# Group-normalised attention with residual, then two batch-normalised sign-weight convolution layers

A Trainium2 kernel in raw Bass, and a series of changes to it. Each change is traced through the code, then its result is given.

A prologue computes the group-norm statistics and bounds, and `attention` then walks two batches, two head pairs each, in eight query blocks of 512 columns against 32 key tiles. The tensor engine forms projections, the products for the row maxima, scores and value products in PSUM. ScalarE evacuates PSUM, while VectorE and GpSimd reduce maxima, sum the tiles of the rotating buffer `prob`, normalise, and add the residual. The result goes to a DRAM scratch tensor by DMA, and `convolutions` reads it back for two batch-normalised layers with sign weights. Each engine has its own instruction stream; counting semaphores order them, many counted per block `it` or per tile `it * KT + kt`.

## The inputs

The reference program's inputs, by name, type and shape:

~~~text
x: float32 [2, 256, 64, 64]
L0_conv_gn_weight: float32 [256]
L0_conv_gn_bias: float32 [256]
L0_conv_qkv_weight: float32 [768, 256]
L0_conv_qkv_bias: float32 [768]
L0_conv_proj_weight: float32 [256, 256]
L0_conv_proj_bias: float32 [256]
L1_conv_gamma0: float32 [256]
L1_conv_beta0: float32 [256]
L1_conv_w0: float32 [256, 256, 3, 3]
L1_conv_gamma1: float32 [256]
L1_conv_beta1: float32 [256]
L1_conv_w1: float32 [256, 256, 3, 3]
~~~

## The kernel

This version passes the check below. Parts that the changes do not touch are left out, as marked.

~~~python
from contextlib import ExitStack
import numpy as np
import concourse.bass as bass
from concourse import mybir
ALU = mybir.AluOpType
ACT = mybir.ActivationFunctionType
F32 = mybir.dt.float32
F16 = mybir.dt.float16
AX = mybir.AxisListType
RMAX = bass.bass_isa.ReduceOp.max
P = 128
B, C, H, W = 2, 256, 64, 64
CB = C // P
HEADS = 4
HD = C // HEADS
GROUPS = 32
N = H * W
TB = 512
NB = N // TB
KT = N // P
QT = TB // P
UNITS = QT * NB
PBUF = 6
TAPS = 9
PW = W + 2
CR = 2 * TB // W
CT = CR * W
BLOCKS = H // CR
EPS = 1e-5
GN_EPS = BN_EPS = EPS
SHIFT = 32768.0
RANGE = 4096.0
GN_MAX = float(np.sqrt(C // GROUPS * N))
BN_MAX = float(np.sqrt(B * N))
GW, GB, QKVB, PB, BN0, BN1 = 0, 2, 4, 10, 12, 16
NPAR = 20
IDENT, GAVG, MASK = 0, P, 2 * P
NCONST = 2 * P + TB
BLOCKS_A = 2 * B * NB
XS = 4
HS = 3
XRANGE = 64.0
PER_BATCH = 2 * (NB - XS) + NB
LEAD = 3
LAG = 3
SUMS_AT = LAG
OUTPUT_AT = LAG - 1
NEGATE_AT = KT - 1 - LEAD
HALF_AT = KT - 4
ROWS_AT = KT - 2
def units_of(qb, kt):
    at = (qb + 1) * UNITS + kt + LEAD
    return [(at // UNITS, at % UNITS)] if at < NB * UNITS else []
def values_after(first, kt):
    if first:
        return [0] if kt == LAG - 1 else [kt - LAG] if kt > LAG else []
    if kt == LAG:
        return []
    return [kt - LAG] if kt < LAG else [kt - LAG - 1] if kt < KT - 1 else [kt - LAG - 1, kt - LAG]
def first_units(kb):
    return [(0, t * NB + kb) for t in range(QT)]
AHEAD = [(1, u) for u in range(LEAD)]
FIRST_UNITS = [unit for kb in range(NB) for unit in first_units(kb)]
STAGE_UNITS = FIRST_UNITS + AHEAD
VISITS = ([(2, 2, 1, 2, 2)] + [(0, 0, 1, 2, 2)] * 3 + [(0, 0, 0, 2, 2)] * 2 +
          [(0, 0, 0, 0, 2), (0, 0, 0, 0, 1)])
STAGE_ROWS = 2
def visit_units(step, visit):
    start = sum(map(sum, VISITS[:step])) + sum(VISITS[step][:visit])
    return STAGE_UNITS[start:start + VISITS[step][visit]]
def raw_load(b, hp, n):
    return b * PER_BATCH + hp * (NB - XS) + n - XS
def residual_load(b, n):
    return b * PER_BATCH + 2 * (NB - XS) + n
def unit_places():
    order = list(STAGE_UNITS)
    for qb in range(NB):
        for kt in range(KT):
            order += units_of(qb, kt)
    return {unit: i for i, unit in enumerate(order)}
PLACE = unit_places()
PAIR_UNITS = NB * UNITS
assert len(PLACE) == PAIR_UNITS
DVE_HALVES = [12, 13, 14, 16, 17, 18, 20, 21, 22, 23, 24, 25, 26]
LAST_HALVES = list(range(2, KT))
NP = 8
DIVIDE_AT = {LAG + 1 + part: part for part in range(NP)}
PS = TB // NP
SPLIT_AT = 16
LAST_BANKS = (5, 1, 2, 0)
def score_bank(it, kt, h):
    if it % NB == NB - 1:
        return LAST_BANKS[(2 * kt + h) % 4]
    return (2 * (it % NB * KT + kt) + h) % 3
def banks_free(it, kt):
    def user(i):
        return score_bank(it // NB * NB + i // (2 * KT), i // 2 % KT, i % 2)
    i = 2 * (it % NB * KT + kt)
    wanted = (user(i), user(i + 1))
    before = [j + 1 for j in range(max(i - 8, 0), i) if user(j) in wanted]
    return 2 * KT * (it // NB * NB) + max(before) if before else 0
def halves(it):
    return LAST_HALVES if it % NB == NB - 1 else DVE_HALVES
def sums_left(it):
    return it % (2 * NB) != 0
def halves_until(it, kt):
    return sum(len(halves(i)) for i in range(it)) + sum(t <= kt for t in halves(it))
class Shared:
    pass
def build(nc, x, qkv_t, proj_t, w0_t, w1_t, par_d, const_d, out):
    x1_d = nc.dram_tensor("x1_scratch", (B, CB, P, N), F32, kind="Internal").ap()
    with ExitStack() as top:
        def sem(name):
            return top.enter_context(nc.semaphore(name))
        def sb(stack, name, shape, dt=F32):
            return stack.enter_context(nc.sbuf_tensor(name, shape, dt))
        ps = top.enter_context(nc.psum_tensor("ps", [P, 8, TB], F32))
# ... lines 118 to 136 left out
        qk_bias = sb(top, "qk_bias", [P, 4])
        proj_bias = sb(top, "proj_bias", [P, CB])
        bn_st = sb(top, "bn_st", [P, CB, B * NB, 6])
        xt = sb(top, "xt", [P, 2, CB, TB])
        x_used = sem("x_used")
        x_in = [sem("x_in0"), sem("x_in1")]
        y_out = [sem("y_out0"), sem("y_out1")]
        pv_done = sem("pv_done")
        w_staged = sem("w_staged")
        wf_in, sign_done, wsum_ready = sem("wf_in"), sem("sign_done"), sem("wsum_ready")
        wmid_step = sem("wmid_step")
        g = Shared()
        g.ps, g.ps_s, g.ps_max, g.ps_o, g.ps_misc, g.par, g.const = ps, ps_s, ps_max, ps_o, ps_misc, par, const
# ... lines 150 to 153 left out
        g.wscale = wscale
        g.x_used, g.x_in, g.pv_done = x_used, x_in, pv_done
        with ExitStack() as first:
            g.own = [slice(0, HD), slice(HD, P)]
            g.shift = sb(first, "shift", [P, P], F16)
            g.m_rows = sb(first, "m_rows", [P, 2, TB], F16)
            g.wst = sb(first, "wst", [P, CB, 3, P])
            g.y32 = sb(first, "y32", [P, 2, 2, TB])
            g.xn = sb(first, "xn", [P, XS, CB, TB])
            g.xn_in = [sem(f"xn_in{s}") for s in range(XS)]
            prologue(nc, x, qkv_t, proj_t, w0_t, par_d, const_d, g)
            attention(nc, x, qkv_t, w0_t, x1_d, g)
        convolutions(nc, x1_d, w1_t, out, g)
def middle_weights(nc, pool, g, signs, wmid, l, c):
    pool.wait_ge(g.sign_done, l * CB + c + 1)
    g0, g1, g2 = (signs[:, c, 3 * i:3 * (i + 1), :] for i in range(3))
    plus, minus = wmid[:, c, 0], wmid[:, c, 1]
    base = (l * CB + c) * 3
    nc.gpsimd.tensor_tensor(minus, g0, g2, ALU.add).then_inc(g.wmid_step, 1)
    pool.wait_ge(g.wmid_step, base + 1)
    nc.gpsimd.tensor_tensor(plus, minus, g1, ALU.add).then_inc(g.wmid_step, 1)
    pool.wait_ge(g.wmid_step, base + 2)
    nc.gpsimd.tensor_tensor(minus, minus, g1, ALU.subtract).then_inc(g.wmid_step, 1)
def sign_weights(nc, act, g, signs, layer, c):
    act.wait_ge(g.wf_in, 16 * (c + (layer * CB + 1)))
    nc.scalar.activation(signs[:, bass.ds(c, 1)].rearrange("p c t o -> p (c t o)"), g.wf[:],
                         ACT.Sign).then_inc(g.sign_done, 1)
    act.wait_ge(g.sign_done, c + (layer * CB + 1))
    nc.scalar.activation(g.wf[:], g.wf[:], ACT.Abs,
                         accum_out=g.wsum[:, layer, bass.ds(c, 1)]).then_inc(g.wsum_ready, 1)
def prologue(nc, x, qkv_t, proj_t, w0_t, par_d, const_d, g):
    par, const, ones = g.par, g.const, g.ones
    with ExitStack() as ctx:
        def sem(name):
            return ctx.enter_context(nc.semaphore(name))
        def sb(name, shape, dt=F32):
            return ctx.enter_context(nc.sbuf_tensor(name, shape, dt))
# ... lines 191 to 217 left out
        @block.sync
        def _(sp):
            for i in range(B * CB):
                sp.dma_start(xf[:, i, :], x[i // CB, i % CB]).then_inc(xf_in[i], 16)
            for s in range(XS):
                sp.dma_start(g.xn[:, s], x[0, :, :, s * TB:(s + 1) * TB].rearrange("c p n -> p c n")).then_inc(
                    g.xn_in[s], 16)
                if s == 1:
                    sp.dma_start(g.wst[:].rearrange("p c j o -> p (c j o)"), qkv_t[0]).then_inc(g.w_staged, 16)
            sp.dma_start(g.wf[:], w0_t[0]).then_inc(g.wf_in, 16)
        @block.scalar
        def _(act):
# ... lines 230 to 232 left out
            act.dma_start(g.proj_w[:], proj_t.rearrange("c p o -> p c o")).then_inc(proj_in, 16)
            act.dma_start(const[:], const_d).then_inc(const_in, 16)
            act.wait_ge(wq_in, 16)
            nc.scalar.activation(wq_abs[:], wq[:], ACT.Abs).then_inc(wq_abs_ready, 1)
# ... lines 237 to 240 left out
        @block.gpsimd
        def _(pool):
            nc.gpsimd.memset(ones[:], 1.0).then_inc(pool_set, 1)
            pool.wait_ge(pool_set, 1)
            nc.gpsimd.memset(g.m_rows[:], 0.0).then_inc(pool_set, 1)
            nc.gpsimd.memset(g.shift[:], 0.0).then_inc(pool_set, 1)
            pool.wait_ge(pool_set, 3)
            for h in range(2):
                s0 = g.own[h].start
                nc.gpsimd.memset(g.shift[s0:s0 + QT, :], SHIFT).then_inc(pool_set, 1)
            pool.wait_ge(pool_set, 5)
            pool.wait_ge(loc_ready, 1)
            nc.gpsimd.partition_all_reduce(g.bound[:], loc[:], P, RMAX).then_inc(bound_ready, 1)
        @block.tensor
        def _(pe):
            mm = nc.tensor.matmul
            pe.wait_ge(wq_abs_ready, 1)
# ... lines 258 to 271 left out
            mm(g.ps[:, 1, 0:2 * B * CB], const[:, GAVG:GAVG + P], mv[:].rearrange("p a b -> p (a b)"),
               start=True, stop=True).then_inc(gmean_mm, 1)
            pe.wait_ge(dev_ready, 1)
            mm(g.ps[:, 2, 0:B * CB], const[:, GAVG:GAVG + P], dev[:], start=True, stop=True).then_inc(gdev_mm, 1)
            pe.sem_inc(g.pv_done, 1)
        @block.vector
        def _(dve):
            steps = [0]
            def step(ins):
                steps[0] += 1
                ins.then_inc(small, 1)
                dve.wait_ge(small, steps[0])
# ... lines 284 to 295 left out
            def stats(i):
                dve.wait_ge(xf_in[i], 16)
                for n in range(NB):
                    last = v.bn_stats(gn_st[:, i, n, :], xf[:, i, n * TB:(n + 1) * TB])
                step(last)
                return v.bn_aggr(mv[:, i, :], gn_st[:, i].rearrange("p n s -> p (n s)"))
# ... lines 302 to 307 left out
            step(v.tensor_reduce(loc[:, 0:2], qkb[:].rearrange("p (j h) -> p j h", j=2), AX.X, ALU.max))
            v.tensor_reduce(loc[:, 2:4], cbound[:], AX.X, ALU.max).then_inc(loc_ready, 1)
            dve.wait_ge(gmean_mm, 1)
            step(v.tensor_copy(mvg[:].rearrange("p a b -> p (a b)"), g.ps[:, 1, 0:2 * B * CB]))
            step(v.tensor_tensor(tmp[:], mv[:, :, 0], mvg[:, :, 0], ALU.subtract))
            v.tensor_tensor(dev[:], tmp[:], tmp[:], ALU.mult).then_inc(dev_ready, 1)
            dve.wait_ge(bound_ready, 1)
            step(v.tensor_scalar(g.bound[:], g.bound[:], 1e-6, None, ALU.max))
# ... lines 316 to 325 left out
            v.scalar_tensor_tensor(out=var[:], in0=g.ps[:, 2, 0:B * CB], scalar=GN_EPS, in1=mvg[:, :, 1],
                                   op0=ALU.add, op1=ALU.add).then_inc(var_ready, 1)
            dve.wait_ge(std_ready, 1)
            step(v.reciprocal(var[:], std[:]))
# ... lines 330 to 332 left out
                step(v.tensor_tensor(tmp[:, s], mvg[:, s, 0], g.gn_a[:, s], ALU.mult))
                step(v.tensor_tensor(g.gn_b[:, s], par[:, GB:GB + 2], tmp[:, s], ALU.subtract))
                step(v.tensor_tensor(g.gn_a[:, s], g.gn_a[:, s], rx[:], ALU.mult))
                step(v.tensor_tensor(g.gn_b[:, s], g.gn_b[:, s], rx[:], ALU.mult))
            dve.sem_inc(g.x_used, 2)
def attention(nc, x, qkv_t, w0_t, x1_d, g):
    xt, y32, wst, x1t = g.xt, g.y32, g.wst, g.y_tile
    own, xn, shift, m_rows = g.own, g.xn, g.shift, g.m_rows
    ident = g.const[:, IDENT:IDENT + P]
    mask = g.const[:, MASK:MASK + TB].rearrange("p (a n) -> p a n", a=QT)
    with ExitStack() as ctx:
        def sem(name):
            return ctx.enter_context(nc.semaphore(name))
        def sb(name, shape, dt=F32):
            return ctx.enter_context(nc.sbuf_tensor(name, shape, dt))
        w_hi, w_lo = (sb(n, [P, CB, 2, P], F16) for n in ("w_hi", "w_lo"))
        x_hi, x_lo = (sb(n, [P, HS, CB, TB], F16) for n in ("x_hi", "x_lo"))
        k_hi, k_lo, q_hi, q_lo = (sb(n, [P, N], F16) for n in ("k_hi", "k_lo", "q_hi", "q_lo"))
        vals = sb("vals", [P, KT, P])
        prob = sb("prob", [P, PBUF, 2 * TB])
        acc_pool = sb("acc_pool", [P, 2, 2 * TB])
        half_sum = sb("half_sum", [P, TB])
        o_raw = sb("o_raw", [P, TB])
        o_all = sb("o_all", [P, CB, N])
        m_part = sb("m_part", [P, 2, 2, UNITS])
        m_max = sb("m_max", [P, 2 * QT])
        m_neg = sb("m_neg", [P, 2 * QT], F16)
        ident16 = sb("ident16", [P, P], F16)
        max_pair = [g.ps_max, g.ps[:, 6:8, :]]
        o_upper = g.ps[:, 3, :]
        def acc_dve(it):
            return g.ps[:, 4, :] if it % NB == NB - 1 else g.ps_misc
        xn_ready = [sem(f"xn_ready{c}") for c in range(CB)]
# ... lines 366 to 380 left out
        rec_ready = sem("rec_ready")
        norm_done = sem("norm_done")
        mx_ready, mx_used = sem("mx_ready"), sem("mx_used")
        m_max_done = sem("m_max_done")
        m_neg_ready = sem("m_neg_ready")
        ident_ready = sem("ident_ready")
        m_rows_ready = sem("m_rows_ready")
        m_rows_done = sem("m_rows_done")
        out_ready = sem("out_ready")
        x1_ready = sem("x1_ready")
        x1_used = sem("x1_used")
        block = ctx.enter_context(nc.Block())
        def cols(i, n=TB):
            return bass.ds(i * n, n)
        @block.sync
        def _(sp):
            def load(b, n, i):
                sp.wait_ge(g.x_used, i + 1)
                sp.dma_start(xt[:, n % 2], x[b, :, :, n * TB:(n + 1) * TB].rearrange("c p n -> p c n")).then_inc(
                    g.x_in[n % 2], 16)
            def store(b, n):
                sp.wait_ge(x1_ready, (b * NB + n + 3) * CB)
                sp.dma_start(x1_d[b, :, :, n * TB:(n + 1) * TB].rearrange("c p n -> p c n"), x1t[:, n % 2]).then_inc(
                    g.y_out[n % 2], 16)
            for b in range(B):
                for hp in range(2):
                    pair = b * 2 + hp
                    for n in range(XS, NB):
                        load(b, n, raw_load(b, hp, n))
                    if pair < B * 2 - 1:
                        sp.wait_ge(v_done, (pair + 1) * NB)
                        sp.dma_start(wst[:].rearrange("p c j o -> p (c j o)"),
                                     qkv_t[1 - hp]).then_inc(g.w_staged, 16)
# ... lines 414 to 423 left out
        def _(pool):
            def split_q(it0, kb):
                if kb == 0:
                    pool.wait_ge(g.pv_done, 1 + it0 * KT)
                pool.wait_ge(q_hi_ready, it0 + kb + 1)
                pool.wait_ge(yq_ready, it0 + kb + 1)
                nc.gpsimd.tensor_tensor(q_lo[:, cols(kb)], y32[:, kb % 2, 0], q_hi[:, cols(kb)],
                                        ALU.subtract).then_inc(qlo_done, 1)
            def split_k(it0, kb):
                if kb == 0:
                    pool.wait_ge(g.pv_done, 1 + it0 * KT)
                pool.wait_ge(k_hi_ready, it0 + kb + 1)
                pool.wait_ge(yk_ready, it0 + kb + 1)
                nc.gpsimd.tensor_tensor(k_lo[:, cols(kb)], y32[:, kb % 2, 1], k_hi[:, cols(kb)],
                                        ALU.subtract).then_inc(klo_done, 1)
            def normalize_input(b, hp, n):
# ... lines 440 to 443 left out
                nc.gpsimd.tensor_scalar(xn[:, n % XS, c], xt[:, n % 2, c], g.gn_a[:, b * CB + c:b * CB + c + 1],
                                        g.gn_b[:, b * CB + c:b * CB + c + 1],
                                        ALU.mult, ALU.add).then_inc(xn_ready[c], 1)
                for c in range(CB):
                    pool.wait_ge(xn_ready[c], it0 + n + 1)
                pool.wait_ge(g.x_used, i + 2)
                pool.sem_inc(g.x_used, 1)
            def split_x(it0, n):
                pool.wait_ge(x_hi_ready, (it0 + n + 1) * CB)
                pool.wait_ge(x_lo_ready, (it0 + n) * CB)
                nc.gpsimd.tensor_tensor(x_lo[:, n % HS], xn[:, n % XS], x_hi[:, n % HS],
                                        ALU.subtract).then_inc(x_lo_ready, CB)
            def sums(it):
                acc = acc_pool[:, it % 2]
                for kt in range(KT):
# ... lines 459 to 463 left out
                    if kt == 1:
                        if it >= 2:
                            pool.wait_ge(sum_ready, it - 1)
                        nc.gpsimd.tensor_tensor(acc, prob[:, (n - 1) % PBUF], tile, ALU.add).then_inc(pool_add, 2)
                        continue
                    pool.wait_ge(pool_add, n)
                    part = slice(TB, 2 * TB) if kt in halves(it) else slice(0, 2 * TB)
                    nc.gpsimd.tensor_tensor(acc[:, part], acc[:, part], tile[:, part], ALU.add).then_inc(pool_add, 1)
                pool.wait_ge(pool_add, (it + 1) * KT)
                pool.wait_ge(half_copied, it + 1)
                nc.gpsimd.tensor_tensor(acc[:, 0:TB], acc[:, 0:TB], half_sum[:], ALU.add).then_inc(tot_ready, 1)
            pool.sem_inc(qlo_done, 2)
            pool.sem_inc(klo_done, 2)
            for b in range(B):
                for hp in range(2):
                    pair = b * 2 + hp
                    it0 = pair * NB
# ... lines 481 to 498 left out
        def _(act):
            def evacuate_q(hp, it0, kb):
                act.wait_ge(q_done, it0 + kb + 1)
                nc.scalar.activation(q_hi[:, cols(kb)], g.ps[:, 1], ACT.Identity, bias=g.qk_bias[:, hp:hp + 1]).then_inc(q_hi_ready, 1)
                act.wait_ge(qlo_done, 1 + it0 + kb)
                nc.scalar.activation(y32[:, kb % 2, 0], g.ps[:, 1], ACT.Identity, bias=g.qk_bias[:, hp:hp + 1]).then_inc(yq_ready, 1)
            def evacuate_k(hp, it0, kb):
                act.wait_ge(k_done, it0 + kb + 1)
                nc.scalar.activation(k_hi[:, cols(kb)], g.ps[:, 0], ACT.Identity, bias=g.qk_bias[:, 2 + hp:3 + hp]).then_inc(k_hi_ready, 1)
                act.wait_ge(klo_done, 1 + it0 + kb)
                nc.scalar.activation(y32[:, kb % 2, 1], g.ps[:, 0], ACT.Identity, bias=g.qk_bias[:, 2 + hp:3 + hp]).then_inc(yk_ready, 1)
            def copy_v(it0, kb):
                act.wait_ge(v_done, it0 + kb + 1)
                nc.scalar.activation(vals[:, kb * QT:(kb + 1) * QT, :],
                                     g.ps[:, 2 + kb % 2].rearrange("p (t d) -> p t d", t=QT),
                                     ACT.Copy).then_inc(v_copied, 1)
# ... lines 515 to 543 left out
                    copy_half(it)
                    copy_output(it)
            def copy_half(it):
                act.wait_ge(dve_add, halves_until(it, KT - 1))
                if it:
                    act.wait_ge(tot_ready, it)
                nc.scalar.activation(half_sum[:], acc_dve(it), ACT.Copy).then_inc(half_copied, 1)
            def copy_output(it):
                act.wait_ge(g.pv_done, 1 + (it + 1) * KT)
                act.wait_ge(norm_done, (it + 1) * NP)
                nc.scalar.activation(o_raw[:], g.ps_o, ACT.Copy).then_inc(o_copied, 1)
            def scale_weights(pair, c, j):
                act.wait_ge(g.w_staged, 16 * (pair + 1))
                nc.scalar.activation(wst[:, c, j], wst[:, c, j], ACT.Copy,
                                     scale=g.wscale[:, j, c:c + 1]).then_inc(w_scaled, 1)
            def split_weights(pair):
                act.wait_ge(w_scaled, 3 * CB * (pair + 1))
                nc.scalar.activation(w_hi[:], wst[:, :, 0:2, :], ACT.Copy).then_inc(w_hi_ready, 1)
            def normalize(pair, n, c):
                i = pair // 2 * CB + c
# ... lines 564 to 573 left out
            def split_x(pair, n):
                it0 = pair * NB
                for c in range(CB):
                    act.wait_ge(xn_ready[c], it0 + n + 1)
                if it0 + n >= HS:
                    act.wait_ge(q_done, it0 + n - HS + 1)
                nc.scalar.activation(x_hi[:, n % HS], xn[:, n % XS], ACT.Copy).then_inc(x_hi_ready, CB)
            def split_part(pair, n, c):
                act.wait_ge(xn_ready[c], pair * NB + n + 1)
                nc.scalar.activation(x_hi[:, n % HS, c], xn[:, n % XS, c], ACT.Copy).then_inc(x_hi_ready, 1)
            act.sem_inc(o_copied, 1)
            nc.scalar.activation(ident16[:], ident, ACT.Copy).then_inc(ident_ready, 1)
            for n in range(HS):
                for c in range(CB):
# ... lines 588 to 592 left out
                normalize(0, HS, c)
            for b in range(B):
                for hp in range(2):
                    pair = b * 2 + hp
                    it0 = pair * NB
                    act.wait_ge(g.pv_done, 1 + it0 * KT)
                    for step in range(NB):
                        if step == 0:
                            for n in range(2):
                                evacuate_k(hp, it0, n)
                                evacuate_q(hp, it0, n)
                        if step + HS < NB:
                            split_x(pair, step + HS)
# ... lines 606 to 622 left out
        def _(pe):
# ... lines 624 to 633 left out
            def project_q(it0, kb):
                if it0 + kb:
                    pe.wait_ge(yq_ready, it0 + kb)
                product(g.ps[:, 1], 0, kb).then_inc(q_done, 1)
            def product(into, j, kb):
                for c in range(CB):
                    for w, x_part in ((w_hi, x_hi), (w_hi, x_lo), (w_lo, x_hi)):
                        last = mm(into, w[:, c, j, :], x_part[:, kb % HS, c, :], start=(c == 0 and x_part is x_hi and w is w_hi),
                                  stop=(c == CB - 1 and w is w_lo))
                return last
# ... lines 644 to 654 left out
            def first_maxima(it0, units):
                for unit in units:
                    i = PLACE[unit]
                    if i == 0 and it0:
                        pe.wait_ge(half_copied, it0)
                    if i == 1:
                        pe.wait_ge(o_copied, it0 + 1)
                        pe.wait_ge(norm_done, it0 * NP + (0 if it0 // NB % 2 else NP))
                    pe.wait_ge(q_hi_ready, it0 + unit[0] + 1)
                    pe.wait_ge(k_hi_ready, it0 + unit[1] % NB + 1)
                    pe.wait_ge(mx_used, it0 * UNITS + max(i, 1))
                    maximum(it0, unit, max_pair[i % 2])
            def maximum(it0, unit, into):
                block, u = unit
                t, kb = u // NB, u % NB
                for h in range(2):
                    last = mm(into[:, h], q_hi[own[h], block * TB + t * P:block * TB + (t + 1) * P],
                              k_hi[own[h], kb * TB:(kb + 1) * TB], start=True, stop=True)
                last.then_inc(mx_ready, 1)
            def maxima_of(it0, units):
                for unit in units:
                    block, u = unit
                    t, kb = u // NB, u % NB
                    pe.wait_ge(mx_used, 1 + it0 * UNITS + PLACE[unit])
                    for h in range(2):
                        for side in own:
                            first = block * TB + t * P + side.start
                            last = mm(g.ps_max[side, h], q_hi[own[h], first:first + HD],
                                      k_hi[own[h], kb * TB:(kb + 1) * TB], start=True, stop=True)
                    last.then_inc(mx_ready, 1)
            def max_rows(it, into):
                pe.wait_ge(ident_ready, 1)
                pe.wait_ge(m_neg_ready, it + 1)
                for h in range(2):
                    last = mm(into[h * HD:h * HD + QT, 0:P], m_neg[:, h * QT:(h + 1) * QT], ident16[:],
                              start=True, stop=True)
                last.then_inc(m_rows_ready, 1)
            def column_sums(it):
                pe.wait_ge(tot_ready, it + 1)
                for h in range(2):
                    last = mm(g.ps_misc[own[h], :], g.ones[:, 0:HD], acc_pool[:, it % 2, h * TB:(h + 1) * TB],
                              start=True, stop=True)
                last.then_inc(sum_ready, 1)
            def values(n):
                pe.wait_ge(exp_done, 2 * (n + 1))
                kt = n % KT
                for keys, into in ((own[0], g.ps_o), (own[1], o_upper)):
                    for h in range(2):
                        last = mm(into[own[h], :], vals[keys, kt, own[h]], prob[keys, n % PBUF, h * TB:(h + 1) * TB],
                                  start=(kt == 0), stop=(kt == KT - 1))
                last.then_inc(g.pv_done, 1)
# ... lines 706 to 721 left out
            def query_block(it, qb):
                first, last = qb == 0, qb == NB - 1
                it0 = it - qb
                for kt in range(KT):
                    scores(it, qb, kt)
                    maxima_of(it0, units_of(qb, kt))
                    if kt == ROWS_AT and not last:
                        pe.wait_ge(half_copied, it + 1)
                        max_rows(it + 1, g.ps_misc)
                    if kt == SUMS_AT and sums_left(it):
                        column_sums(it - 1)
                    for old in values_after(first, kt):
                        if old == 0 and first:
                            pe.wait_ge(mx_used, 1 + it0 * UNITS + len(STAGE_UNITS))
                        elif old == 0:
                            pe.wait_ge(o_copied, it + 1)
                            pe.wait_ge(o_summed, it)
                        values(it * KT + old)
                if last:
                    for old in range(KT - LAG, KT):
                        values(it * KT + old)
            def output_projection(b, n2, s, later):
                pe.wait_ge(norm_done, b * (2 * NB * NP) + (2 * NB - later + 1) * NP)
                pe.wait_ge(x1_ready, (b * NB + n2 * 2 + s + 1) * CB)
                if s:
                    pe.wait_ge(o_summed, (b + 1) * 2 * NB)
# ... lines 748 to 787 left out
        def _(dve):
            v = nc.vector
            dve.sem_inc(v_copied, 2)
            dve.sem_inc(norm_done, NP)
            dve.sem_inc(mx_used, 1)
            dve.sem_inc(x1_ready, 2 * CB)
            dve.sem_inc(x1_used, 2 * CB)
            for s in range(2):
                dve.sem_inc(g.y_out[s], 16)
            def maximum(it0, unit, source):
                block, u = unit
                dve.wait_ge(mx_ready, it0 * UNITS + PLACE[unit] + 1)
                v.tensor_reduce(m_part[:, block % 2, :, u], source, AX.X, ALU.max).then_inc(mx_used, 1)
            def maxima_of(it0, units):
                for unit in units:
                    maximum(it0, unit, g.ps_max)
            def scale_weights(pair):
                dve.wait_ge(g.w_staged, 16 * (pair + 1))
                for c in range(CB):
                    for j in range(3):
                        v.tensor_scalar(wst[:, c, j], wst[:, c, j], g.wscale[:, j, c:c + 1], None,
                                        ALU.mult).then_inc(w_scaled, 1)
            def split_weights(pair):
                dve.wait_ge(w_hi_ready, pair + 1)
                v.tensor_tensor(w_lo[:], wst[:, :, 0:2, :], w_hi[:], ALU.subtract).then_inc(w_lo_ready, 1)
            def split_x(pair, n):
                for c in range(CB):
                    split_part(pair, n, c)
            def split_part(pair, n, c):
                dve.wait_ge(x_hi_ready, (pair * NB + n) * CB + c + 1)
                dve.wait_ge(x_lo_ready, (pair * NB + n) * CB + c)
                v.tensor_tensor(x_lo[:, n % HS, c], xn[:, n % XS, c], x_hi[:, n % HS, c],
                                ALU.subtract).then_inc(x_lo_ready, 1)
            def first_maxima(it0, units):
                for unit in units:
                    maximum(it0, unit, max_pair[PLACE[unit] % 2])
            def negate_max(it):
                block = it % NB
                done = max(PLACE[block, u] for u in range(UNITS)) + 1
                dve.wait_ge(mx_used, 1 + (it - block) * UNITS + done)
                v.tensor_reduce(m_max[:], m_part[:, block % 2].rearrange("p h (t k) -> p (h t) k", k=NB), AX.X,
                                ALU.max).then_inc(m_max_done, 1)
                dve.wait_ge(m_max_done, it + 1)
                v.tensor_scalar(m_neg[:], m_max[:], -1.0 / SHIFT, None, ALU.mult).then_inc(m_neg_ready, 1)
            def write_max_rows(it, slot, source):
                dve.wait_ge(m_rows_ready, it + 1)
                v.tensor_tensor(m_rows[:, slot].rearrange("p (a n) -> p a n", a=QT),
                                source[:, 0:P].unsqueeze(1).to_broadcast([P, QT, P]),
                                mask, ALU.mult).then_inc(m_rows_done, 1)
            def invert(it, part):
                if part == 0:
                    dve.wait_ge(sum_ready, it + 1)
                c = slice(part * PS, (part + 1) * PS)
                v.reciprocal(g.ps_misc[:, c], g.ps_misc[:, c]).then_inc(rec_ready, 1)
            def normalize(it, part):
                if part == 0:
# ... lines 844 to 848 left out
                v.tensor_tensor(o_all[:, hp, qb * TB + part * PS:qb * TB + (part + 1) * PS], o_raw[:, c],
                                g.ps_misc[:, c], ALU.mult).then_inc(norm_done, 1)
            def divide(it, part):
                if part:
                    normalize(it, part - 1)
                invert(it, part)
                if part == NP - 1:
                    normalize(it, part)
            def add_half(it, kt):
                if kt not in halves(it):
                    return
                done = halves_until(it, kt)
                dve.wait_ge(exp_done, 2 * (it * KT + kt) + 1)
                tile, acc = prob[:, (it * KT + kt) % PBUF, 0:TB], acc_dve(it)
                if kt == halves(it)[0]:
                    if sums_left(it) and it % NB != NB - 1:
                        dve.wait_ge(norm_done, (it + 1) * NP)
                    v.tensor_copy(acc, tile).then_inc(dve_add, 1)
                else:
                    dve.wait_ge(dve_add, done - 1)
                    v.tensor_tensor(acc, acc, tile, ALU.add).then_inc(dve_add, 1)
            def add_upper(it):
                dve.wait_ge(o_copied, it + 2)
                v.tensor_tensor(o_raw[:], o_raw[:], o_upper, ALU.add).then_inc(o_summed, 1)
            def query_block(it, qb):
                first, last = qb == 0, qb == NB - 1
# ... lines 875 to 891 left out
                        if 0 < i <= HS * CB:
                            split_part((it + 1) // NB, (i - 1) // CB, (i - 1) % CB)
                if last:
                    add_half(it, KT - 1)
                    add_upper(it)
            def residual(b, n2, s):
                nn = b * NB + n2 * 2 + s
                dve.wait_ge(out_ready, nn + 1)
                dve.wait_ge(g.x_in[s], 16 * (residual_load(b, n2 * 2 + s) // 2 + 1))
                dve.wait_ge(g.y_out[s], 16 * (b * (NB // 2) + n2 + 1))
                dve.wait_ge(x1_used, (nn + 1) * CB)
                for m in range(CB):
                    v.scalar_tensor_tensor(out=x1t[:, s, m], in0=g.ps_s[:, s, m],
                                           scalar=g.proj_bias[:, m:m + 1], in1=xt[:, s, m],
                                           op0=ALU.add, op1=ALU.add).then_inc(x1_ready, 1)
                dve.wait_ge(x1_ready, (nn + 3) * CB)
                dve.sem_inc(g.x_used, 1)
            def statistics(b, n2, s):
                nn = b * NB + n2 * 2 + s
                for m in range(CB):
                    v.bn_stats(g.bn_st[:, m, nn, :],
                               x1t[:, s, m]).then_inc(x1_used, 1)
            scale_weights(0)
            split_weights(0)
            for n in range(HS):
                split_x(0, n)
            for b in range(B):
                for hp in range(2):
# ... lines 920 to 934 left out
def convolutions(nc, x1_d, w1_t, out, g):
    with ExitStack() as ctx:
        def sem(name):
            return ctx.enter_context(nc.semaphore(name))
        def sb(name, shape, dt=F32):
            return ctx.enter_context(nc.sbuf_tensor(name, shape, dt))
# ... lines 941 to 977 left out
        def where(k):
            b, q = k // BLOCKS % B, k % BLOCKS
            return b, q, max(q * CR - 1, 0), min((q + 1) * CR + 1, H)
        def slot_rows(k):
            b, q, first, end = where(k)
            return slice(first - (q * CR - 1), end - (q * CR - 1))
        @block.sync
        def _(sp):
            def load_rows(k):
                b, q, first, end = where(k)
                if k >= 2:
                    sp.wait_ge(comb_done, (k - 1) * CB * 4)
                for c in range(CB):
                    sp.dma_start(rows[:, k % 2, c, slot_rows(k), :].rearrange("p r w -> p (r w)"),
                                 x1_d[b, c, :, first * W:end * W]).then_inc(rows_in[k % 2][c], 16)
            def load_weights(c):
                sp.wait_ge(g.wsum_ready, CB + c)
                sp.dma_start(g.wf[:], w1_t[c]).then_inc(g.wf_in, 16)
            def load_residual(k):
                b, q, _, _ = where(k)
                sp.dma_start(res[k % 2], x1_d[b, :, :, q * CT:(q + 1) * CT].rearrange("c p n -> p c n")).then_inc(
                    res_in[k % 2], 16)
            for b in range(B):
                for s in range(2):
                    sp.wait_ge(g.y_out[s], 16 + 16 * (b + 1) * NB // 2)
                for q in range(BLOCKS):
                    load_rows(b * BLOCKS + q)
                    if q == 1:
                        load_weights(b)
            for k in range(2):
                load_residual(k)
            for k in range(B * BLOCKS):
                b, q, _, _ = where(k)
                sp.wait_ge(res_done, (k + 1) * CB)
                sp.dma_start(out[b, :, :, q * CT:(q + 1) * CT].rearrange("c p n -> p c n"), res[k % 2]).then_inc(
                    res_out[k % 2], 16)
                if k + 2 < B * BLOCKS:
                    sp.wait_ge(res_out[k % 2], 16 * (k // 2 + 1))
                    load_residual(k + 2)
            for s in range(2):
                sp.wait_ge(res_out[s], 16 * B * BLOCKS // 2)
        @block.gpsimd
        def _(pool):
            edges = parts[:].rearrange("p s c h k r w -> p (s c h k r) w")
            nc.gpsimd.memset(edges[:, :, 0:1], 0.0).then_inc(border, 1)
            nc.gpsimd.memset(edges[:, :, PW - 1:PW], 0.0).then_inc(border, 1)
            for c in range(CB):
                middle_weights(nc, pool, g, signs1, wmid[1], 1, c)
            for k in range(B * BLOCKS):
                b, q, _, _ = where(k)
                pool.wait_ge(res_in[k % 2], 16 * (k // 2 + 1))
                for m in range(CB):
                    pool.wait_ge(conv_evac, CB + (B * BLOCKS + k) * CB + m + 1)
                    nc.gpsimd.tensor_tensor(res[k % 2][:, m], res[k % 2][:, m], hid[:, m, b, q * CT:(q + 1) * CT],
                                            ALU.add).then_inc(res_done, 1)
        @block.scalar
        def _(act):
# ... lines 1035 to 1045 left out
            def split_hi(k, blocks=range(CB)):
                if k >= 2:
                    act.wait_ge(conv_ready, (k - 1) * CB)
                for c in blocks:
                    for pos in range(4):
                        act.wait_ge(comb_done, (k * CB + c) * 4 + pos + 1)
                        nc.scalar.activation(parts[:, k % 2, c, 0, pos, :, 1:W + 1], comb[:, c, pos],
                                             ACT.Copy).then_inc(hi_done, 1)
            def half(l, k):
                for m in range(CB):
                    act.wait_ge(conv_ready, k * CB + m + 1)
                    act.wait_ge(mid_done, k * CB + m + 1)
                    nc.scalar.activation(half1[:, m], g.ps[:, 4 * m + 1, :], ACT.Copy,
                                         scale=cs[:, l, 1:2]).then_inc(half_done, 1)
# ... lines 1060 to 1080 left out
            def weights(l, c, pos, dx):
                if pos in (1, 2):
                    return wmid[l][:, c, pos - 1, dx]
                return signs[l][:, c, (0 if pos == 0 else 6) + dx]
# ... lines 1085 to 1115 left out
        def _(dve):
            v = nc.vector
            steps = [0]
            def step(ins):
                steps[0] += 1
                ins.then_inc(small, 1)
                dve.wait_ge(small, steps[0])
# ... lines 1123 to 1134 left out
            def layer_scale(l):
                dve.wait_ge(wsum_mm, l + 1)
                step(v.tensor_scalar(wmean[:], g.ps[:, 7, 0:1], 1.0 / (C * C * TAPS * RANGE), None, ALU.mult))
                step(v.tensor_tensor(cs[:, l, 0:1], wmean[:], g.bound[:, 2 + l:3 + l], ALU.mult))
                for i, f in ((1, 0.5), (2, -0.5), (3, -1.0)):
                    last = v.tensor_scalar(cs[:, l, i:i + 1], cs[:, l, 0:1], f, None, ALU.mult)
                last.then_inc(scale_ready, 1)
                dve.wait_ge(scale_ready, l + 1)
            def lo_part(k, c, pos):
                dve.wait_ge(hi_done, (k * CB + c) * 4 + pos + 1)
                hi, lo = (parts[:, k % 2, c, h, pos, :, 1:W + 1] for h in range(2))
                v.tensor_tensor(lo, comb[:, c, pos], hi, ALU.subtract).then_inc(lo_done, 1)
# ... lines 1147 to 1187 left out
                    if l == 0:
                        for j in range(2):
                            n = q * 2 + j
                            v.bn_stats(g.bn_st[:, m, b * NB + n, :],
                                       hid[:, m, b, n * TB:(n + 1) * TB]).then_inc(stats_done, 1)
            dve.sem_inc(mid_done, CB)
            for l in range(2):
                if l:
                    dve.wait_ge(stats_done, B * NB * CB)
                batch_norm(l)
                k0, k1 = l * B * BLOCKS, (l + 1) * B * BLOCKS
                for k in range(k0, k1 + 1):
                    if k < k1:
# ... lines 1201 to 1205 left out
def constants():
    c = np.zeros((P, NCONST), np.float32)
    c[:, IDENT:IDENT + P] = np.eye(P)
    size = C // GROUPS
    c[:, GAVG:GAVG + P] = np.kron(np.eye(P // size), np.ones((size, size))) / size
    for t in range(QT):
        c[[t, HD + t], MASK + t * P:MASK + (t + 1) * P] = 1.0
    return c
def columns(*vectors):
    return np.ascontiguousarray(np.concatenate([np.asarray(v).reshape(-1, P) for v in vectors]).T)
def kernel(**inputs):
    import concourse.bacc as bacc
    from concourse.bass_utils import run_bass_kernel_spmd
# ... lines 1219 to 1231 left out
    args = [nc.dram_tensor(f"in_{k}", v.shape, F32, kind="ExternalInput").ap() for k, v in arrays.items()]
    args.append(nc.dram_tensor("out_y", (B, CB, P, N), F32, kind="ExternalOutput").ap())
# ... lines 1234 to 1237 left out
~~~

## The check

Each version is built for the chip and then run in the instruction-level simulator with its race detector on. The run must end, and the outputs must be finite and agree with the reference within bounds. A version can fail by a data race (a PSUM bank conflict among them), a semaphore race, a deadlock, NaN or inf, wrong values, a read of memory that it has not written, or a refusal by the build. The simulator fills memory that was never written with NaN and refuses most reads of bytes that still belong to an earlier tile.

## Change 1, to the kernel above

This one passes the check and is taken as given; later changes start from it.

~~~diff
--- before.py
+++ after.py
@@ -20,7 +20,7 @@
 KT = N // P
 QT = TB // P
 UNITS = QT * NB
-PBUF = 6
+PBUF = 7
 TAPS = 9
 PW = W + 2
 CR = 2 * TB // W
@@ -35,14 +35,14 @@
 GW, GB, QKVB, PB, BN0, BN1 = 0, 2, 4, 10, 12, 16
 NPAR = 20
 IDENT, GAVG, MASK = 0, P, 2 * P
-NCONST = 2 * P + TB
+NCONST = 2 * P + QT
 BLOCKS_A = 2 * B * NB
 XS = 4
 HS = 3
 XRANGE = 64.0
 PER_BATCH = 2 * (NB - XS) + NB
 LEAD = 3
-LAG = 3
+LAG = 4
 SUMS_AT = LAG
 OUTPUT_AT = LAG - 1
 NEGATE_AT = KT - 1 - LEAD
@@ -81,7 +81,7 @@
 PLACE = unit_places()
 PAIR_UNITS = NB * UNITS
 assert len(PLACE) == PAIR_UNITS
-DVE_HALVES = [12, 13, 14, 16, 17, 18, 20, 21, 22, 23, 24, 25, 26]
+DVE_HALVES = list(range(13, 27))
 LAST_HALVES = list(range(2, KT))
 NP = 8
 DIVIDE_AT = {LAG + 1 + part: part for part in range(NP)}
@@ -339,7 +339,7 @@
     xt, y32, wst, x1t = g.xt, g.y32, g.wst, g.y_tile
     own, xn, shift, m_rows = g.own, g.xn, g.shift, g.m_rows
     ident = g.const[:, IDENT:IDENT + P]
-    mask = g.const[:, MASK:MASK + TB].rearrange("p (a n) -> p a n", a=QT)
+    mask = g.const[:, MASK:MASK + QT].unsqueeze(2).to_broadcast([P, QT, P])
     with ExitStack() as ctx:
         def sem(name):
             return ctx.enter_context(nc.semaphore(name))
@@ -351,7 +351,7 @@
         vals = sb("vals", [P, KT, P])
         prob = sb("prob", [P, PBUF, 2 * TB])
         acc_pool = sb("acc_pool", [P, 2, 2 * TB])
-        half_sum = sb("half_sum", [P, TB])
+        half_sum = g.y_tile[:, 1, CB - 1]
         o_raw = sb("o_raw", [P, TB])
         o_all = sb("o_all", [P, CB, N])
         m_part = sb("m_part", [P, 2, 2, UNITS])
@@ -547,7 +547,8 @@
                 act.wait_ge(dve_add, halves_until(it, KT - 1))
                 if it:
                     act.wait_ge(tot_ready, it)
-                nc.scalar.activation(half_sum[:], acc_dve(it), ACT.Copy).then_inc(half_copied, 1)
+                act.wait_ge(g.y_out[1], 16 + 16 * (it // (2 * NB)) * (NB // 2))
+                nc.scalar.activation(half_sum, acc_dve(it), ACT.Copy).then_inc(half_copied, 1)
             def copy_output(it):
                 act.wait_ge(g.pv_done, 1 + (it + 1) * KT)
                 act.wait_ge(norm_done, (it + 1) * NP)
@@ -900,6 +901,8 @@
                 dve.wait_ge(g.x_in[s], 16 * (residual_load(b, n2 * 2 + s) // 2 + 1))
                 dve.wait_ge(g.y_out[s], 16 * (b * (NB // 2) + n2 + 1))
                 dve.wait_ge(x1_used, (nn + 1) * CB)
+                if s:
+                    dve.wait_ge(tot_ready, (b + 1) * 2 * NB)
                 for m in range(CB):
                     v.scalar_tensor_tensor(out=x1t[:, s, m], in0=g.ps_s[:, s, m],
                                            scalar=g.proj_bias[:, m:m + 1], in1=xt[:, s, m],
@@ -1209,7 +1212,7 @@
     size = C // GROUPS
     c[:, GAVG:GAVG + P] = np.kron(np.eye(P // size), np.ones((size, size))) / size
     for t in range(QT):
-        c[[t, HD + t], MASK + t * P:MASK + (t + 1) * P] = 1.0
+        c[[t, HD + t], MASK + t] = 1.0
     return c
 def columns(*vectors):
     return np.ascontiguousarray(np.concatenate([np.asarray(v).reshape(-1, P) for v in vectors]).T)
~~~

## Change 2, on top of change 1

~~~diff
--- before.py
+++ after.py
@@ -157,6 +157,7 @@
             g.own = [slice(0, HD), slice(HD, P)]
             g.shift = sb(first, "shift", [P, P], F16)
             g.m_rows = sb(first, "m_rows", [P, 2, TB], F16)
+            g.m_neg = sb(first, "m_neg", [P, 2, HD], F16)
             g.wst = sb(first, "wst", [P, CB, 3, P])
             g.y32 = sb(first, "y32", [P, 2, 2, TB])
             g.xn = sb(first, "xn", [P, XS, CB, TB])
@@ -244,11 +245,12 @@
             pool.wait_ge(pool_set, 1)
             nc.gpsimd.memset(g.m_rows[:], 0.0).then_inc(pool_set, 1)
             nc.gpsimd.memset(g.shift[:], 0.0).then_inc(pool_set, 1)
-            pool.wait_ge(pool_set, 3)
+            nc.gpsimd.memset(g.m_neg[:], 0.0).then_inc(pool_set, 1)
+            pool.wait_ge(pool_set, 4)
             for h in range(2):
                 s0 = g.own[h].start
                 nc.gpsimd.memset(g.shift[s0:s0 + QT, :], SHIFT).then_inc(pool_set, 1)
-            pool.wait_ge(pool_set, 5)
+            pool.wait_ge(pool_set, 6)
             pool.wait_ge(loc_ready, 1)
             nc.gpsimd.partition_all_reduce(g.bound[:], loc[:], P, RMAX).then_inc(bound_ready, 1)
         @block.tensor
@@ -337,7 +339,7 @@
             dve.sem_inc(g.x_used, 2)
 def attention(nc, x, qkv_t, w0_t, x1_d, g):
     xt, y32, wst, x1t = g.xt, g.y32, g.wst, g.y_tile
-    own, xn, shift, m_rows = g.own, g.xn, g.shift, g.m_rows
+    own, xn, shift, m_rows, m_neg = g.own, g.xn, g.shift, g.m_rows, g.m_neg
     ident = g.const[:, IDENT:IDENT + P]
     mask = g.const[:, MASK:MASK + QT].unsqueeze(2).to_broadcast([P, QT, P])
     with ExitStack() as ctx:
@@ -356,7 +358,6 @@
         o_all = sb("o_all", [P, CB, N])
         m_part = sb("m_part", [P, 2, 2, UNITS])
         m_max = sb("m_max", [P, 2 * QT])
-        m_neg = sb("m_neg", [P, 2 * QT], F16)
         ident16 = sb("ident16", [P, P], F16)
         max_pair = [g.ps_max, g.ps[:, 6:8, :]]
         o_upper = g.ps[:, 3, :]
@@ -471,7 +472,7 @@
                     nc.gpsimd.tensor_tensor(acc[:, part], acc[:, part], tile[:, part], ALU.add).then_inc(pool_add, 1)
                 pool.wait_ge(pool_add, (it + 1) * KT)
                 pool.wait_ge(half_copied, it + 1)
-                nc.gpsimd.tensor_tensor(acc[:, 0:TB], acc[:, 0:TB], half_sum[:], ALU.add).then_inc(tot_ready, 1)
+                nc.gpsimd.tensor_tensor(acc[:, 0:TB], acc[:, 0:TB], half_sum, ALU.add).then_inc(tot_ready, 1)
             pool.sem_inc(qlo_done, 2)
             pool.sem_inc(klo_done, 2)
             for b in range(B):
@@ -687,8 +688,8 @@
                 pe.wait_ge(ident_ready, 1)
                 pe.wait_ge(m_neg_ready, it + 1)
                 for h in range(2):
-                    last = mm(into[h * HD:h * HD + QT, 0:P], m_neg[:, h * QT:(h + 1) * QT], ident16[:],
-                              start=True, stop=True)
+                    for side in own:
+                        last = mm(into[own[h], side], m_neg[side, h], ident16[side, side], start=True, stop=True)
                 last.then_inc(m_rows_ready, 1)
             def column_sums(it):
                 pe.wait_ge(tot_ready, it + 1)
@@ -829,7 +830,8 @@
                 v.tensor_reduce(m_max[:], m_part[:, block % 2].rearrange("p h (t k) -> p (h t) k", k=NB), AX.X,
                                 ALU.max).then_inc(m_max_done, 1)
                 dve.wait_ge(m_max_done, it + 1)
-                v.tensor_scalar(m_neg[:], m_max[:], -1.0 / SHIFT, None, ALU.mult).then_inc(m_neg_ready, 1)
+                v.tensor_scalar(m_neg[:, :, 0:QT], m_max[:].rearrange("p (h t) -> p h t", h=2), -1.0 / SHIFT, None,
+                                ALU.mult).then_inc(m_neg_ready, 1)
             def write_max_rows(it, slot, source):
                 dve.wait_ge(m_rows_ready, it + 1)
                 v.tensor_tensor(m_rows[:, slot].rearrange("p (a n) -> p a n", a=QT),
~~~

The change moves `m_neg` to a zero-filled buffer of `HD` columns per head and splits the two `max_rows` products into four matmuls over halves of the partitions. Two things are to be checked: whether matmuls from different row halves never write the same PSUM bank and partitions at once, and whether all `m_neg` columns that `max_rows` reads are written, with the `pool_set` counts covering the new memset.

`own` holds partitions 0–63 and 64–127. In `max_rows` the stationary operand is `m_neg[side, h]`, so `side` picks the row half of the array. The output is `into[own[h], side]`, where `side` picks only columns 0–63 or 64–127. For `h` = 0 the two matmuls use rows 0–63 and rows 64–127, and both write partitions 0–63 of one bank. The waits on `ident_ready` and `m_neg_ready` stand before the loop, and nothing stands between the pair. The Trainium skill's page "PSUM — Partial Sum Buffer" says that different row tiles of one tiling mode writing one bank and quadrant collide, with an error from four fp32 columns on; here there are 64. In `maxima_of` the row half changes with `h`, and `g.ps_max[side, h]` changes bank with it.

`tensor_scalar` writes columns 0–3 of each head, and the memset covers all 64. Four memsets reach `pool_set` 4 and two bands reach 6. The all-reduce follows that wait, and the DVE passes `bound_ready` before it writes `m_neg`. These columns and counts hold.

Every call of `max_rows` issues such an unordered pair, which would collide on the chip too.

Verdict: it fails with a data race.

Result: the version failed with a data race.

~~~text
PsumBankConflict: PSUM bank conflict (core 0): PE WRITE(ps) and the earlier PE WRITE(ps) both use PSUM bank 2, partitions 0-31, and nothing orders them: the earlier instruction is PE instruction #235 and engine PE is only synchronized with PE instructions through #230. PSUM collision: two Tensor Engine matmuls from different row tiles (stationary operands at SBUF partitions 0 and 64, tiling mode 64x64) write the same PSUM bank quadrant (partitions 0-63 and 0-63) without ordering. The PE array runs different row tiles of one tiling mode concurrently; on trn2 this is NRT error 1004 (PSUM_COLLISION) at 4 or more fp32 columns per matmul and silently wrong sums at 1-2 columns. Order the two with a semaphore wait, or put them on different banks. (neuron-cc's scheduler fences such pairs, in a pass concourse does not run; Tile serializes the accesses to each PSUM bank.)
[cut]
~~~

## Change 3, on top of change 1

~~~diff
--- before.py
+++ after.py
@@ -42,7 +42,7 @@
 XRANGE = 64.0
 PER_BATCH = 2 * (NB - XS) + NB
 LEAD = 3
-LAG = 4
+LAG = 3
 SUMS_AT = LAG
 OUTPUT_AT = LAG - 1
 NEGATE_AT = KT - 1 - LEAD
@@ -81,7 +81,7 @@
 PLACE = unit_places()
 PAIR_UNITS = NB * UNITS
 assert len(PLACE) == PAIR_UNITS
-DVE_HALVES = list(range(13, 27))
+DVE_HALVES = [12, 13, 14, 16, 17, 18, 20, 21, 22, 23, 24, 25, 26]
 LAST_HALVES = list(range(2, KT))
 NP = 8
 DIVIDE_AT = {LAG + 1 + part: part for part in range(NP)}
@@ -101,6 +101,8 @@
     return 2 * KT * (it // NB * NB) + max(before) if before else 0
 def halves(it):
     return LAST_HALVES if it % NB == NB - 1 else DVE_HALVES
+def inner_blocks(it):
+    return it - it // NB
 def sums_left(it):
     return it % (2 * NB) != 0
 def halves_until(it, kt):
@@ -157,6 +159,7 @@
             g.own = [slice(0, HD), slice(HD, P)]
             g.shift = sb(first, "shift", [P, P], F16)
             g.m_rows = sb(first, "m_rows", [P, 2, TB], F16)
+            g.m_neg = sb(first, "m_neg", [P, 2, HD], F16)
             g.wst = sb(first, "wst", [P, CB, 3, P])
             g.y32 = sb(first, "y32", [P, 2, 2, TB])
             g.xn = sb(first, "xn", [P, XS, CB, TB])
@@ -244,11 +247,12 @@
             pool.wait_ge(pool_set, 1)
             nc.gpsimd.memset(g.m_rows[:], 0.0).then_inc(pool_set, 1)
             nc.gpsimd.memset(g.shift[:], 0.0).then_inc(pool_set, 1)
-            pool.wait_ge(pool_set, 3)
+            nc.gpsimd.memset(g.m_neg[:], 0.0).then_inc(pool_set, 1)
+            pool.wait_ge(pool_set, 4)
             for h in range(2):
                 s0 = g.own[h].start
                 nc.gpsimd.memset(g.shift[s0:s0 + QT, :], SHIFT).then_inc(pool_set, 1)
-            pool.wait_ge(pool_set, 5)
+            pool.wait_ge(pool_set, 6)
             pool.wait_ge(loc_ready, 1)
             nc.gpsimd.partition_all_reduce(g.bound[:], loc[:], P, RMAX).then_inc(bound_ready, 1)
         @block.tensor
@@ -337,7 +341,7 @@
             dve.sem_inc(g.x_used, 2)
 def attention(nc, x, qkv_t, w0_t, x1_d, g):
     xt, y32, wst, x1t = g.xt, g.y32, g.wst, g.y_tile
-    own, xn, shift, m_rows = g.own, g.xn, g.shift, g.m_rows
+    own, xn, shift, m_rows, m_neg = g.own, g.xn, g.shift, g.m_rows, g.m_neg
     ident = g.const[:, IDENT:IDENT + P]
     mask = g.const[:, MASK:MASK + QT].unsqueeze(2).to_broadcast([P, QT, P])
     with ExitStack() as ctx:
@@ -356,7 +360,6 @@
         o_all = sb("o_all", [P, CB, N])
         m_part = sb("m_part", [P, 2, 2, UNITS])
         m_max = sb("m_max", [P, 2 * QT])
-        m_neg = sb("m_neg", [P, 2 * QT], F16)
         ident16 = sb("ident16", [P, P], F16)
         max_pair = [g.ps_max, g.ps[:, 6:8, :]]
         o_upper = g.ps[:, 3, :]
@@ -384,7 +387,7 @@
         m_max_done = sem("m_max_done")
         m_neg_ready = sem("m_neg_ready")
         ident_ready = sem("ident_ready")
-        m_rows_ready = sem("m_rows_ready")
+        m_rows_ready, half_rows_done = sem("m_rows_ready"), sem("half_rows_done")
         m_rows_done = sem("m_rows_done")
         out_ready = sem("out_ready")
         x1_ready = sem("x1_ready")
@@ -471,7 +474,7 @@
                     nc.gpsimd.tensor_tensor(acc[:, part], acc[:, part], tile[:, part], ALU.add).then_inc(pool_add, 1)
                 pool.wait_ge(pool_add, (it + 1) * KT)
                 pool.wait_ge(half_copied, it + 1)
-                nc.gpsimd.tensor_tensor(acc[:, 0:TB], acc[:, 0:TB], half_sum[:], ALU.add).then_inc(tot_ready, 1)
+                nc.gpsimd.tensor_tensor(acc[:, 0:TB], acc[:, 0:TB], half_sum, ALU.add).then_inc(tot_ready, 1)
             pool.sem_inc(qlo_done, 2)
             pool.sem_inc(klo_done, 2)
             for b in range(B):
@@ -687,9 +690,17 @@
                 pe.wait_ge(ident_ready, 1)
                 pe.wait_ge(m_neg_ready, it + 1)
                 for h in range(2):
-                    last = mm(into[h * HD:h * HD + QT, 0:P], m_neg[:, h * QT:(h + 1) * QT], ident16[:],
-                              start=True, stop=True)
+                    last = mm(into[h * HD:h * HD + QT, 0:P], m_neg[:, h, 0:QT], ident16[:], start=True, stop=True)
                 last.then_inc(m_rows_ready, 1)
+            def half_rows(it, across):
+                if across:
+                    pe.wait_ge(half_rows_done, inner_blocks(it))
+                else:
+                    pe.wait_ge(m_neg_ready, it + 1)
+                for h in range(2):
+                    side = own[1 - h if across else h]
+                    last = mm(g.ps_misc[own[h], side], m_neg[side, h], ident16[side, side], start=True, stop=True)
+                last.then_inc(m_rows_ready if across else half_rows_done, 1)
             def column_sums(it):
                 pe.wait_ge(tot_ready, it + 1)
                 for h in range(2):
@@ -728,7 +739,7 @@
                     maxima_of(it0, units_of(qb, kt))
                     if kt == ROWS_AT and not last:
                         pe.wait_ge(half_copied, it + 1)
-                        max_rows(it + 1, g.ps_misc)
+                        half_rows(it + 1, False)
                     if kt == SUMS_AT and sums_left(it):
                         column_sums(it - 1)
                     for old in values_after(first, kt):
@@ -738,6 +749,8 @@
                             pe.wait_ge(o_copied, it + 1)
                             pe.wait_ge(o_summed, it)
                         values(it * KT + old)
+                    if kt == ROWS_AT and not last:
+                        half_rows(it + 1, True)
                 if last:
                     for old in range(KT - LAG, KT):
                         values(it * KT + old)
@@ -829,7 +842,8 @@
                 v.tensor_reduce(m_max[:], m_part[:, block % 2].rearrange("p h (t k) -> p (h t) k", k=NB), AX.X,
                                 ALU.max).then_inc(m_max_done, 1)
                 dve.wait_ge(m_max_done, it + 1)
-                v.tensor_scalar(m_neg[:], m_max[:], -1.0 / SHIFT, None, ALU.mult).then_inc(m_neg_ready, 1)
+                v.tensor_scalar(m_neg[:, :, 0:QT], m_max[:].rearrange("p (h t) -> p h t", h=2), -1.0 / SHIFT, None,
+                                ALU.mult).then_inc(m_neg_ready, 1)
             def write_max_rows(it, slot, source):
                 dve.wait_ge(m_rows_ready, it + 1)
                 v.tensor_tensor(m_rows[:, slot].rearrange("p (a n) -> p a n", a=QT),
~~~

The change restores `LAG` and `DVE_HALVES`, pads `m_neg` with zeros to `HD` columns, and computes inner blocks' maximum rows in two `half_rows` passes around `values`. Two things are to be checked: whether `half_rows_done` reaches exactly `inner_blocks(it)` before the second pass shares the bank of `ps_misc`, and whether `ps_misc` is complete, every element read having been written, when `m_rows_ready` releases `write_max_rows`.

`half_rows(it + 1, False)` runs in every block but a pair's last, so for blocks 1–7, 9–15 and so on, and adds one to `half_rows_done` on its `h` = 1 matmul. `it - it // NB` gives 1 at block 1, 7 at block 7, 8 at block 9 and 14 at block 15: exactly the first passes so far. The Trainium skill's page "TensorE: Matmul & The Clock Gate" says matmuls complete in program order, so the count covers `h` = 0 too. Within a pass the two row halves write opposite partition halves; the other row half enters a quadrant only after the wait.

The first pass fills partitions 0–63 by columns 0–63 and 64–127 by 64–127; the second fills the other two squares. That is all of `source[:, 0:P]`. `start=True` clears written bits, not data, and nothing accumulates. Each `m_neg[side, h]` has 4 columns from the DVE and 60 from the memset, which `pool_set` 6 and `bound_ready` order first.

`half_copied` still frees `ps_misc` beforehand, and for these inner blocks `m_rows_ready` rises only on the second pass's last matmul, once per block.

Verdict: it passes the check.

Result: the version passed the check.

## Change 4, on top of change 1

~~~diff
--- before.py
+++ after.py
@@ -471,7 +471,7 @@
                     nc.gpsimd.tensor_tensor(acc[:, part], acc[:, part], tile[:, part], ALU.add).then_inc(pool_add, 1)
                 pool.wait_ge(pool_add, (it + 1) * KT)
                 pool.wait_ge(half_copied, it + 1)
-                nc.gpsimd.tensor_tensor(acc[:, 0:TB], acc[:, 0:TB], half_sum[:], ALU.add).then_inc(tot_ready, 1)
+                nc.gpsimd.tensor_tensor(acc[:, 0:TB], acc[:, 0:TB], half_sum, ALU.add).then_inc(tot_ready, 1)
             pool.sem_inc(qlo_done, 2)
             pool.sem_inc(klo_done, 2)
             for b in range(B):
@@ -901,8 +901,6 @@
                 dve.wait_ge(g.x_in[s], 16 * (residual_load(b, n2 * 2 + s) // 2 + 1))
                 dve.wait_ge(g.y_out[s], 16 * (b * (NB // 2) + n2 + 1))
                 dve.wait_ge(x1_used, (nn + 1) * CB)
-                if s:
-                    dve.wait_ge(tot_ready, (b + 1) * 2 * NB)
                 for m in range(CB):
                     v.scalar_tensor_tensor(out=x1t[:, s, m], in0=g.ps_s[:, s, m],
                                            scalar=g.proj_bias[:, m:m + 1], in1=xt[:, s, m],
@@ -1212,7 +1210,7 @@
     size = C // GROUPS
     c[:, GAVG:GAVG + P] = np.kron(np.eye(P // size), np.ones((size, size))) / size
     for t in range(QT):
-        c[[t, HD + t], MASK + t] = 1.0
+        c[[t, HD + t], MASK + t * P:MASK + (t + 1) * P] = 1.0
     return c
 def columns(*vectors):
     return np.ascontiguousarray(np.concatenate([np.asarray(v).reshape(-1, P) for v in vectors]).T)
~~~

The change drops the `[:]` on `half_sum` in `sums`, removes the `tot_ready` wait from `residual`, and fills the mask in `constants` over `P` columns per tile. Two things are to be checked: whether `residual` writes `x1t[:, 1, CB - 1]` only after the last read of `half_sum`, and whether the columns filled in `constants` match the `QT` columns that `mask` broadcasts.

`half_sum` is `g.y_tile[:, 1, CB - 1]`, with or without `[:]`, and `residual` with `s` = 1 and `m` = 1 writes the same 512 columns. The last reader in batch 0 is the final add of `sums(15)`, which waits for `half_copied` 16 and raises `tot_ready` to 16. `residual` now waits for `out_ready`, `x_in`, `y_out` and `x1_used`, none of which that add raises. Behind `out_ready`, `output_projection` stops `later` blocks short: with `later` = 1 it asks `norm_done` for 128, which the initial 8 and blocks 0–14 supply. Block 15's division, the one that needs `tot_ready` 16, is outside. Its `o_summed` wait reaches `add_upper(15)` and, through `o_copied`, ACT's copies, but not that last Pool add. The DVE write is therefore unordered against the Pool's read.

In `constants`, `MASK` is 256 and `NCONST` 260. The slice for `t` = 0 is cut to four columns; those from 384, 512 and 640 are empty. All four tiles get tile 0's maxima, a second fault. That shift enters `prob` and its sums alike, and outputs are compared only after the run, so the race is met first.

Verdict: it fails with a data race.

Result: the version failed with a data race.

~~~text
RaceCondition: Single-core race (core 0)
WRITE(y_tile) without proper synchronization with prior op READ(y_tile) which is Pool instruction #574, but this WRITE is only synchronized with Pool instructions through #566.
Prior Instruction I-2099 :  PL TensorTensor wait:S[half_copied]>=16 out=[dt.float32@acc_pool_set+1024:[[2048, 128], [1, 512]]] in=[dt.float32@acc_pool_set+1024:[[2048, 128], [1, 512]], dt.float32@y_tile_set+1536:[[2048, 128], [1, 512]]] op=AluOpType.add  update:S[tot_ready]++1
[cut]
~~~
